# A change to a kernel

A Trainium2 kernel in raw Bass. Each change is traced through the code before it is run; then its result is given, and at the end why.

## The inputs

The reference program's inputs, by name, type and shape:

~~~text
x: float32 [32, 128, 128]
ctx_2048: float32 [32, 77, 256]
mask_BxS2_if0: int32 [32, 77]
g_xattn: float32 [2]
g_ffn: float32 [2]
L0_xattn_Wq: float32 [128, 1024]
L0_xattn_Wkv: float32 [256, 2048]
L0_xattn_null_kv: float32 [2, 64]
L0_xattn_Wout: float32 [1024, 128]
L0_xattn_ln_scale: float32 [128]
L0_xattn_ln_bias: float32 [128]
L0_ffn_w1: float32 [512, 128]
L0_ffn_conv_w: float32 [512, 1, 3]
L0_ffn_conv_b: float32 [512]
L0_ffn_w2: float32 [128, 512]
L1_xattn_W_in: float32 [128, 128]
L1_xattn_b_in: float32 [128]
L1_xattn_g_res: float32 [128]
L1_xattn_g_init: float32 [256]
L1_ffn_Wg: float32 [128, 8]
L1_ffn_W1: float32 [8, 128, 512]
L1_ffn_b1: float32 [8, 512]
L1_ffn_W2: float32 [8, 512, 128]
L1_ffn_b2: float32 [8, 128]
~~~

## The kernel

This version passes the check below. Parts that the changes do not touch are left out, as marked.

~~~python
from contextlib import ExitStack
import numpy as np
import concourse.bass as bass
from concourse import mybir
F32 = mybir.dt.float32
F32R = mybir.dt.float32r
BF16 = mybir.dt.bfloat16
I32 = mybir.dt.int32
U32 = mybir.dt.uint32
ALU = mybir.AluOpType
ACT = mybir.ActivationFunctionType
AX = mybir.AxisListType
MAGIC = 1.5 * 2.0**23
LN_EPS = 1e-5
XATTN_EPS = 1e-6
QUANT_FLOOR = 1e-5
PATCH_CLIP = 65536.0
def need(eng, sem, count):
    if isinstance(count, int) and count <= 0:
        return
    eng.wait_ge(sem, count)
def chain(eng, sem, count):
    done = [0]
    def link(ins, wait=need):
        done[0] += 1
        ins.then_inc(sem, 1)
        wait(eng, sem, count + done[0])
    return link
def build(nc, a, out):
    B, S, D = a["x"].shape
    J, C = a["ctx_2048"].shape[1:]
    INNER = a["L0_xattn_Wq"].shape[1]
    DH = a["L0_xattn_null_kv"].shape[1]
    H = INNER // DH
    F = a["L0_ffn_w1"].shape[0]
    E = a["L1_ffn_Wg"].shape[1]
    FF = a["L1_ffn_W1"].shape[2]
    assert S == 128 and D == 128 and C == 256 and DH == 64 and B % 4 == 0
    GB = 4
    NG = B // GB
    QH = H // 4
    JN = J + 1
    CC = C // 128
    FC = F // 128
    FFC = FF // 128
    SCALE = DH**-0.5
    CAP = B * S + 128
    TILES = 2 * B * S // 128 + E
    PADS = 2 * E
    DX = D + 1
    POWERS = 12
    CT_LAST = 4 * (NG - 2) + 3 + 8 + 1
# ... lines 53 to 57 left out
    with ctx:
        def sb(name, shape, dtype=F32):
            return ctx.enter_context(nc.sbuf_tensor(name, shape, dtype))
        def sem(name):
            return ctx.enter_context(nc.semaphore(name))
        x_res = sb("x_res", [128, B, D])
        G = sb("G", [128, 2, GB, H, JN])
# ... lines 65 to 76 left out
        before = sb("before", [128, 128], BF16)
        ones_bf = sb("ones_bf", [128, 128], BF16)
        ident = sb("ident", [128, 128])
# ... lines 80 to 108 left out
        V = sb("V", [JN, 2, H, DH + 1])
# ... lines 110 to 153 left out
        row_f = sb("row_f", [128, 2])
        row_out = sb("row_out", [128, 4, 1], U32)
        pad_row = sb("pad_row", [1, E], I32)
        tile_no = sb("tile_no", [1, TILES])
        tile_at = sb("tile_at", [1, 2, TILES], I32)
        n_rows = sb("n_rows", [1, 4, E])
        best_all = sb("best_all", [128, B, 2])
        at_all = sb("at_all", [128, B, 2])
        flat = G[:, :, :, :, :].rearrange("p a b h j -> p (a b h j)")
        taken = [0]
        def part(n):
            taken[0] += n
            assert taken[0] <= 2 * GB * H * JN
            return flat[:, taken[0] - n:taken[0]]
        wq = part(INNER)
        wk = part(CC * INNER).rearrange("p (c n) -> p c n", c=CC)
        wqT = part(INNER).rearrange("p (h d) -> p h d", d=D)
        wkT = part(CC * INNER).rearrange("p (h c) -> p h c", c=C)
        w1 = part(FC * D).rearrange("p (c d) -> p c d", c=FC)
        w2 = part(F)
        wtap = part(FC * 3 * D).rearrange("p (c t d) -> p c t d", c=FC, t=3)
        w_in = part(D)
        w2t = part(F // 2).bitcast(BF16)
        eW1 = flat[:, 0:E * FF].rearrange("p (e f) -> p e f", e=E)
        b2r = flat[:, 2 * E * FF:2 * E * FF + E * D].rearrange("p (e d) -> p e d", e=E)
        eW2 = flat[:, E * FF:2 * E * FF].rearrange("p (e c d) -> p e c d", e=E, c=FFC)
        wv = ffn[:, :, :].rearrange("p (c a) n -> p c (a n)", c=CC)
        eq = attnT[:, :, :, :].rearrange("p a c s -> p (a c s)")[:, 0:16 * J].bitcast(BF16).rearrange(
            "p (t j) -> p t j", t=32)
        at_most = ffn[0:1, :, :].rearrange("p a n -> p (a n)")[:, 0:TILES * E].rearrange("p (t e) -> p t e", e=E)
        at_most_n = ffn[0:1, :, :].rearrange("p a n -> p (a n)")[:, TILES * E:2 * TILES * E].rearrange("p (t e) -> p t e", e=E)
        tile_f = ffn[0:1, :, :].rearrange("p a n -> p (a n)")[:, 2 * TILES * E:2 * TILES * E + 6 * TILES].rearrange("p (i t) -> p i t", i=6)
        len_i = sb("len_i", [128, J], I32)
        len_f = sb("len_f", [128, J])
        len_sum = sb("len_sum", [128, J])
        len_wrap = sb("len_wrap", [128, J])
        token_no = sb("token_no", [128, 32])
        edge = sb("edge", [128, 32])
        edges = sb("edges", [B, S])
        edge_sum = sb("edge_sum", [B, S])
        zero_row = sb("zero_row", [128, 128])
        plug = sb("plug", [B, S], BF16)
        with ExitStack() as first:
            def weights(name, shape):
                return first.enter_context(nc.sbuf_tensor(name, shape, F32R))
            A_hi = weights("A_hi", [128, CC, H, D])
            A_lo = weights("A_lo", [128, CC, H, D])
            wv_hi = weights("wv_hi", [128, CC, INNER])
        eb1 = sb("eb1", [128, E, FF])
        xt = sb("xt", [128, 4, DX])
        xtT = sb("xtT", [128, 2, 128])
        hb = sb("hb", [128, 2, FF])
        hbT = sb("hbT", [128, 2, FFC, 128])
        ye = sb("ye", [128, 4, D])
        pads = sb("pads", [128, PADS, DX])
        yg = pads[:, :, :].rearrange("p t d -> p (t d)")[:, 0:4 * GB * D].rearrange("p (i b k d) -> p i b k d", i=2, b=GB, k=2)
        bank = [ctx.enter_context(nc.psum_tensor(f"bank{i}", [128, 512], F32)) for i in range(8)]
        SC, PT, AV, YH, GC, VO, T1, T2 = bank
        edge_d = nc.dram_tensor("edge_d", (B, S), F32, kind="Internal").ap()
        xe_d = nc.dram_tensor("xe_d", (E * CAP + 128 * E, DX), F32, kind="Internal").ap()
        ye_d = nc.dram_tensor("ye_d", (2 * B * S + 128 * PADS, D), F32, kind="Internal").ap()
        plug_d = nc.dram_tensor("plug_d", (B, S), BF16, kind="Internal").ap()
        ld_names = ["wq", "wk", "x0", "x1", "wv", "wout", "len", "small", "row", "edge", "plug_st", "plug", "moe"]
        ld = {n: sem(f"loaded_{n}") for n in ld_names}
        ld_rows = [sem(f"loaded_rows{i}") for i in range(2)]
        ld_patch = [sem(f"loaded_patch{i}") for i in range(2)]
        prep_pe = sem("prep_pe")
# ... lines 221 to 227 left out
        wsum_ready = sem("wsum_ready")
        wtap_ready = sem("wtap_ready")
        w2t_ready = sem("w2t_ready")
        gates_ready = sem("gates_ready")
        shift_ready = sem("shift_ready")
        main_ready = sem("main_ready")
        names = """s_done pT_done av_done oT_done G_done V_done xT_done conv_done qT_done w2_done hT_done
            T3_done L1_done T4_done gate_done dep_done cT_done y_done
            exp_ready oT_ready pT_ready G_ready xThi_ready T3_ready cThi_ready hT_ready tanh_ready qT_ready xsT_ready
            norm_ready sub_ready V_ready h1_ready h3_ready xTlo_ready cTlo_ready pick_ready conv_ready z_ready
            xq_ready x3_ready x4_ready xs_ready hp_ready dep_ready gate_taken y_taken x2_ready
            st1 st2 st3 st4 sty stc rs1 rs2 rs3 rs4 rsy rsc q_ready xb_ready cv_ready
            c_soft c_norm c_y c_st c_h2 c_conv c_gate c_pool1 c_pool2 c_pool3 c_pool4 c_pooly c_poolc
            g_exp stored c_moe moe_sum mask_ready pos_done pos_taken row_ready so_far_ready c_row
            scattered0 scattered1 n_done rows_known tiles_known padded xt_in0 xt_in1 xt_in2 xt_in3 xT_out xT_in
            h_out hb_in hbT_out hbT_in y_out ye_in ye_st0 ye_st1 ye_st2 ye_st3 pads_ready id_ready out_id got0 got1""".split()
        m = {n: sem(n) for n in names}
        raw_sem = [sem(f"raw_{n}") for n in ("y", "x", "x2", "x3", "x4", "c")]
        def valid(b, n=B):
            return not isinstance(b, int) or 0 <= b < n
        def apart(eng, sem, count):
            if isinstance(count, int) and count <= 0:
                return
            if not isinstance(count, int):
                at = counts[eng.engine]
                eng.reg_mov(at, count)
                count = at
            eng.wait_ge(main_ready, 1)
            eng.wait_ge(sem, count)
        def pad_experts(eng, experts):
            eng.wait_ge(m["rows_known"], 1)
            for e in experts:
                at = eng.value_load(pad_row[0:1, e:e + 1], min_val=0, max_val=E * CAP - 128)
                eng.dma_start(xe_d[bass.ds(at, 128), :], pads[:, e, :]).then_inc(m["padded"], 16)
        def expert(eng, i, j):
            at = tile_at[0:1, 1, i:i + 1] if isinstance(i, int) else tile_at[0:1, 1, bass.ds(i, 1)]
            e = eng.value_load(at, min_val=0, max_val=E - 1)
            eng.reg_mov(experts[eng.engine][j % 4], e)
            return e
        def expert_before(eng, j):
            return eng.snap(experts[eng.engine][(j - 2) % 4], min_val=0, max_val=E - 1)
        def G_banks(g):
            return (GC, SC, PT, AV) if isinstance(g, int) and g < 0 else (GC,)
        def upto(n, last):
            return min(n, last) if isinstance(n, int) else n
        def back(b, q, k, d):
            return b + (q - d) // 4, (q - d) % 4, (k + (q - d) // 4) % 4
        def program(eng, slot):
            def group(g):
                for j in range(16):
                    slot(g, j // 4, j % 4, 4 * g + j // 4, 16 * g + j)
            for g in (-2, -1, 0, 1):
                group(g)
            with eng.Fori(2, NG - 1) as g:
                group(g)
            for g in (NG - 1, NG):
                group(g)
# ... lines 285 to 288 left out
        SMALL = 17
        LEN_LOADS = 4
        NULL_LOADS = 4
        @block.sync
        def _(sp):
# ... lines 294 to 304 left out
            for dst, src in (
                (tap_gain[:, :, :], a["L0_ffn_conv_w"].rearrange("(c p) o t -> p c (o t)", p=128)),
                (gates[:, 0:2], a["g_xattn"].partition_broadcast(128)),
                (gates[:, 2:4], a["g_ffn"].partition_broadcast(128)),
                (w_in, a["L1_xattn_W_in"]),
                (g_res[:, :], a["L1_xattn_g_res"].rearrange("(p o) -> p o", o=1)),
                (ln_gain[:, :], a["L0_xattn_ln_scale"].partition_broadcast(128)),
                (ln_shift[:, :], a["L0_xattn_ln_bias"].partition_broadcast(128)),
                (w_gate[:, :], a["L1_ffn_Wg"]),
                (conv_b[:, :], a["L0_ffn_conv_b"].partition_broadcast(128)),
                (b_in[:, :], a["L1_xattn_b_in"].partition_broadcast(J)),
                (g_init[:, :], a["L1_xattn_g_init"][0:D].partition_broadcast(J)),
            ):
                sp.dma_start(dst, src).then_inc(ld["small"], 16)
# ... lines 319 to 329 left out
            sp.dma_start(plug_d, plug[:, :]).then_inc(ld["plug_st"], 16)
            sp.wait_ge(ld["plug_st"], 16)
            sp.dma_start(plug_rows[:, :, :], plug_d.partition_broadcast(J)).then_inc(ld["plug"], 16)
            def slot(g, k, q, b, s):
                if q == 0:
                    if not isinstance(b, int) or 0 <= b + 9 < CT_LAST:
                        need(sp, m["cT_done"], b + 8)
                        sp.dma_start(rows[:, (k + 1) % 2, :], a["ctx_2048"][(b + 9) % B]).then_inc(ld_rows[(k + 1) % 2], 16)
                    if valid(b - 1):
                        need(sp, m["hp_ready"], b - 2)
                        sp.dma_start(patch[:, (k + 1) % 2, :], a["ctx_2048"][b - 1]).then_inc(ld_patch[(k + 1) % 2], 16)
            program(sp, slot)
            for i in range(2):
                sp.wait_ge(ld_rows[i], 16 * ((CT_LAST + 2 - i) // 2))
            sp.wait_ge(m["s_done"], 4 * B)
            sp.dma_start(eW1, a["L1_ffn_W1"].rearrange("e p f -> p e f")).then_inc(ld["moe"], 16)
            sp.dma_start(eW2, a["L1_ffn_W2"].rearrange("e (c p) d -> p e c d", p=128)).then_inc(ld["moe"], 16)
            sp.dma_start(b2r, a["L1_ffn_b2"].partition_broadcast(128)).then_inc(ld["moe"], 16)
            sp.wait_ge(m["G_done"], 16 * NG)
            sp.dma_start(eb1[:, :, :], a["L1_ffn_b1"].partition_broadcast(128)).then_inc(ld["moe"], 16)
            sp.wait_ge(m["pads_ready"], 2)
            sp.dma_start(xe_d[E * CAP:E * CAP + 128 * E, :].rearrange("(t p) d -> p t d", p=128), pads[:, E:PADS, :])\
                .then_inc(m["padded"], 16)
            pad_experts(sp, range(0, E // 2))
            for i in range(2):
                sp.wait_ge(m[f"scattered{i}"], 16 * B)
            sp.wait_ge(m["tiles_known"], 1)
            sp.wait_ge(m["padded"], 16 * (E + 1))
            def load_tile(u, j):
                at = sp.value_load(tile_at[0:1, 0, bass.ds(4 * u + j, 1)], min_val=0, max_val=E * CAP + 128 * (E - 1))
                sp.dma_start(xt[:, j, :], xe_d[bass.ds(at, 128), :]).then_inc(m[f"xt_in{j}"], 16)
            for j in range(4):
                load_tile(0, j)
            with sp.Fori(1, TILES // 4) as u:
                for j in range(4):
                    sp.wait_ge(m["xT_out"], 4 * u - 3 + j)
                    sp.wait_ge(m["out_id"], 4 * u - 3 + j)
                    load_tile(u, j)
            out_v = out.rearrange("(t b) s d -> t s b d", b=GB)
            with sp.Fori(0, NG) as t:
                sp.wait_ge(m["moe_sum"], 2 * GB * (t + 1))
                sp.dma_start(out_v[t], x_res[:, bass.ds(GB * t, GB), :]).then_inc(m["stored"], 16)
            sp.wait_ge(m["stored"], 16 * NG)
        @block.gpsimd
        def _(pool):
            pool.memset(nullk[:, :], 0.0).then_inc(prep_pool, 1)
            pool.memset(V[:, :, :, :], 1.0).then_inc(prep_pool, 1)
            pool.memset(ident[:, :], 0.0).then_inc(prep_pool, 1)
            pool.memset(ones[:, :], 1.0).then_inc(prep_pool, 1)
            pool.memset(half[:, :], -0.5).then_inc(prep_pool, 1)
# ... lines 380 to 384 left out
            step = chain(pool, prep_pool, 9)
            step(pool.affine_select(out=ident[:, :], in_=ident[:, :], compare_op=ALU.not_equal, fill=1.0, base=0,
                                    pattern=[[-1, 128]], channel_multiplier=1))
            for i in range(4):
# ... lines 389 to 410 left out
            def rstd(b, var, root, ready, sem_c, src, eps, stat):
                apart(pool, stat, b + 1)
                step = chain(pool, sem_c, b)
                step(pool.tensor_scalar(var[:, :], src, eps, None, ALU.add))
                pool.tensor_tensor(root[:, :], var[:, :], half[0:root.shape[0], :], ALU.pow).then_inc(ready, 1)
            def slot(g, k, q, b, s):
                if isinstance(b, int) and b == B + 1 and q == 0:
                    pool.wait_ge(m["V_done"], 4 * B)
                    pool.wait_ge(m["G_done"], 16 * NG)
                    pool.memset(pads[:, :, :], 0.0).then_inc(m["pads_ready"], 1)
                    pool.wait_ge(m["pads_ready"], 1)
                    pool.iota(pads[:, :, D], pattern=[[128, PADS]], base=2 * B * S, channel_multiplier=1,
                              allow_small_or_imprecise_dtypes=True).then_inc(m["pads_ready"], 1)
                if q == 0:
                    if valid(b - 2):
# ... lines 426 to 474 left out
            def put(u, j):
                i = 4 * u + j
                apart(pool, m["ye_in"], i + 1)
                apart(pool, m["out_id"], i + 1)
                pool.indirect_dma_start(ye_d, bass.IndirectOffsetOnAxis(ap=row_out[:, j, :], axis=0), ye[:, j, :], None)\
                    .then_inc(m[f"ye_st{j}"], 16)
            for j in range(4):
                put(0, j)
# ... lines 483 to 485 left out
            for j in range(4):
                pool.wait_ge(m[f"ye_st{j}"], 16 * (TILES // 4))
        JOBS = 21
        A_JOBS = range(6, 14)
        TAP_JOBS = range(17, 20)
        def a_job(n):
            r = (n - 6) % 4
            return (n - 6) // 4, 8 * (r // 2) + r % 2
        def low_parts(n):
            return sum(j in A_JOBS or j in TAP_JOBS for j in range(n))
        @block.tensor
        def _(pe):
# ... lines 498 to 547 left out
            def split3(o, w_hi, w_lo, x_hi, x_lo, first, last):
                pe.matmul(o, w_lo, x_hi, start=first, stop=False)
                pe.matmul(o, w_hi, x_lo, start=False, stop=False)
                return pe.matmul(o, w_hi, x_hi, start=False, stop=last)
            def slot(g, k, q, b, s):
                if q == 3 and valid(b - 4):
# ... lines 554 to 556 left out
                    pe.matmul(AV[:, 264:264 + E], before[:, :], mask[:, :], start=True, stop=False)
                    pe.matmul(AV[:, 264:264 + E], ones_bf[:, :], so_far[:, :], start=False, stop=True).then_inc(m["pos_done"], 1)
                if valid(s - 2, 4 * B):
                    t = s - 2
# ... lines 561 to 572 left out
                if valid(b):
# ... lines 574 to 576 left out
                    pe.matmul(SC[:, 0:QH * JN], hT[:, k % 2, :],
                              G[:, g % 2, k, QH * q:QH * q + QH, :].rearrange("p h j -> p (h j)"),
                              start=True, stop=True).then_inc(m["s_done"], 1)
                if valid(b + 1):
                    need(pe, m["cv_ready"], 2 * (b + 2))
# ... lines 582 to 588 left out
                if q == 1 and valid(b - 4):
                    need(pe, m["xs_ready"], b - 3)
                    need(pe, m["x4_ready"], b - 3)
                    pe.transpose(T2[:, 0:S], xs[:, k % 2, 0, 0:D], ident[:, :]).then_inc(m["T4_done"], 1)
                if q == 1 and valid(b - 3):
                    need(pe, m["qT_ready"], b - 2)
# ... lines 595 to 597 left out
                if q == 2 and valid(b - 2):
                    need(pe, m["xq_ready"], b - 1)
                    need(pe, m["x3_ready"], b - 2)
                    pe.transpose(T1[:, 0:S], xq[:, :], ident[:, :]).then_inc(m["xT_done"], 1)
                if q == 3:
                    if valid(b - 3):
# ... lines 604 to 606 left out
                        pe.matmul(T2[:, 0:D], h3T[:, :], w_inT[:, :], start=True, stop=False)
                        pe.matmul(T2[:, 0:D], pick[:, :], dep[:, :], start=False, stop=True).then_inc(m["L1_done"], 1)
                    if valid(b - 2):
                        need(pe, m["hp_ready"], b - 1)
                        need(pe, m["conv_ready"], b - 1)
                        pe.matmul(T1[0:J, 0:D], scanT[:, :], hp[:, :], start=True, stop=True).then_inc(m["dep_done"], 1)
                if valid(s - 1, 4 * B):
                    t = s - 1
# ... lines 615 to 620 left out
                if valid(g + 1, NG):
# ... lines 622 to 627 left out
                    for c in range(CC):
                        mm = split3(to[:, 0:GB * J], A_hi[:, c, h, :], A_lo[:, c, h, :],
                                    ctxT_hi[:, (g + 1) % 2, c, :], ctxT_lo[:, (g + 1) % 2, c, :], c == 0, c == CC - 1)
                    mm.then_inc(m["G_done"], 1)
                if q == 0 and valid(b - 3):
                    need(pe, m["q_ready"], b - 2)
# ... lines 634 to 637 left out
                if q == 1:
                    if valid(b - 4):
                        need(pe, m["xsT_ready"], b - 3)
                        pe.matmul(T2[:, 0:E], xsT[:, :], w_gate[:, :], start=True, stop=True).then_inc(m["gate_done"], 1)
                    if not isinstance(b, int) or 0 <= b + 8 < CT_LAST:
                        need(pe, ld_rows[k % 2], 16 * (2 * g + (k + 8) // 2 + 1))
# ... lines 644 to 650 left out
                if q == 2:
                    if valid(b + 1):
# ... lines 653 to 655 left out
                        need(pe, m["y_taken"], b - 1)
                        pe.transpose(YH[:, 0:S], h1[:, :], ident[:, :]).then_inc(m["hT_done"], 1)
                    if valid(b - 2):
                        need(pe, m["xThi_ready"], b - 1)
# ... lines 660 to 664 left out
                    if valid(b - 3):
                        need(pe, m["h3_ready"], b - 2)
                        need(pe, m["gate_taken"], b - 3)
                        pe.transpose(T2[:, 0:S], h3[:, :], ident[:, :]).then_inc(m["T3_done"], 1)
                if q == 3 and valid(b - 1):
                    need(pe, m["oT_ready"], 4 * b)
# ... lines 671 to 674 left out
                                       start=(i == 0), stop=(i == INNER // 128 - 1))
                    mm.then_inc(m["y_done"], 1)
                if valid(s - 3, 4 * B):
                    t = s - 3
                    bt, qt, kt = back(b, q, k, 3)
                    need(pe, m["norm_ready"], t + 1)
                    need(pe, m["oT_ready"], t)
                    need(pe, m["V_ready"], upto(s + 5, 4 * B))
                    for i in range(2):
                        mm = pe.transpose(VO[:, 256 + 128 * i:384 + 128 * i], attn[:, qt % 2, 128 * i:128 * i + 128], ident[:, :])
                    mm.then_inc(m["oT_done"], 1)
            program(pe, slot)
            pe.wait_ge(m["so_far_ready"], B)
            pe.wait_ge(m["pos_taken"], B)
            pe.matmul(AV[:, 264:264 + E], ones_bf[:, :], so_far[:, :], start=True, stop=True).then_inc(m["n_done"], 1)
            pe.wait_ge(ld["moe"], 64)
            pe.wait_ge(m["tiles_known"], 1)
            def transpose_rows(i, j):
                pe.wait_ge(m[f"xt_in{j % 4}"], 4 * (i - j % 4) + 16)
                need(pe, m["xT_in"], i - 1)
                pe.transpose(bank[j % 2][:, 0:128], xt[:, j % 4, 0:D], ident[:, :]).then_inc(m["xT_out"], 1)
            def tile(i, j, n=TILES):
                if valid(i, n):
                    e = expert(pe, i, j)
                    pe.wait_ge(m["xT_in"], i + 1)
                    need(pe, m["hb_in"], i - 1)
                    pe.matmul(bank[2 + j % 2][:, :], xtT[:, j % 2, :], eW1[:, e, :], start=True, stop=True)\
                        .then_inc(m["h_out"], 1)
                if valid(i + 1, n):
                    transpose_rows(i + 1, j + 1)
                if valid(i - 2, n):
                    w = eW2[:, expert_before(pe, j), :, :]
                    pe.wait_ge(m["hbT_in"], i - 1)
                    need(pe, m["ye_in"], i - 3)
                    for c in range(FFC):
                        mm = pe.matmul(bank[6 + j % 2][:, 0:D], hbT[:, j % 2, c, :], w[:, c, :], start=(c == 0), stop=(c == FFC - 1))
                    mm.then_inc(m["y_out"], 1)
                if valid(i - 1, n):
                    pe.wait_ge(m["hb_in"], i)
                    need(pe, m["hbT_in"], i - 2)
                    for c in range(FFC):
                        mm = pe.transpose(bank[4 + (j + 1) % 2][:, 128 * c:128 * c + 128], hb[:, (j + 1) % 2, 128 * c:128 * c + 128], ident[:, :])
                    mm.then_inc(m["hbT_out"], 1)
            transpose_rows(0, 0)
            for j in range(4):
                tile(j, j)
            with pe.Fori(1, TILES // 4 - 1) as u:
                for j in range(4):
                    tile(4 * u + j, j)
            for j in range(6):
                tile(TILES - 4 + j, j)
        @block.scalar
        def _(act):
            for i in range(LEN_LOADS):
                act.dma_start(len_i[B * i:B * i + B, :], a["mask_BxS2_if0"]).then_inc(ld["len"], 16)
            act.dma_start(w1, a["L0_ffn_w1"].rearrange("(c p) d -> p c d", p=128)).then_inc(ld["small"], 16)
            act.dma_start(w2, a["L0_ffn_w2"]).then_inc(ld["small"], 16)
            for n in range(JOBS):
                b8 = bank[n % 8]
                act.wait_ge(prep_pe, n + 1)
                if n < 2:
                    ins = act.activation(wqT[:, 4 * n:4 * n + 4, :].rearrange("p h d -> p (h d)"), b8[:, :], ACT.Copy, scale=SCALE)
                elif n < 6:
                    ins = act.activation(wkT[:, 2 * (n - 2):2 * (n - 2) + 2, :].rearrange("p h c -> p (h c)"), b8[:, :], ACT.Copy)
                elif n < 14:
                    c, h0 = a_job(n)
                    ins = act.activation(A_hi[:, c, h0:h0 + 7:2, :], b8[:, :].rearrange("p (h d) -> p h d", h=4), ACT.Copy)
                elif n == 14:
                    ins = act.activation(gnull[:, :], b8[:, 0:H], ACT.Copy)
                elif n == 15:
                    ins = act.activation(wmean[:, :], b8[:, 0:2], ACT.Copy, scale=1.0 / (F * D))
                elif n == 16:
                    ins = act.activation(w_inT[:, :], b8[:, 0:128], ACT.Copy, scale=g_res[:, :])
                elif n < 20:
                    ins = act.activation(tap_hi[:, n - 17, :], b8[:, :], ACT.Copy)
                else:
                    ins = act.activation(w2q[:, :, :].rearrange("p c d -> p (c d)"), b8[:, 0:256].bitcast(BF16), ACT.Copy)
                ins.then_inc(prep_act, 1)
                if n == 13:
                    act.wait_ge(ld["wv"], 16)
# ... lines 755 to 758 left out
            def slot(g, k, q, b, s):
# ... lines 760 to 791 left out
                if valid(s - 1, 4 * B):
# ... lines 793 to 796 left out
                    act.activation(probsT[:, qt % 2, :, :].rearrange("p h s -> p (h s)"), PT[0:JN, :], ACT.Copy)\
                        .then_inc(m["pT_ready"], 1)
                if valid(g + 1, NG):
                    h = 4 * k + q
                    n = 16 * (g + 1) + h
                    need(act, m["G_done"], n + 1)
                    need(act, m["s_done"], 16 * g)
                    act.activation(G[:, (g + 1) % 2, :, h, 0:J], G_banks(g)[h % len(G_banks(g))][:, 0:GB * J].rearrange("p (b j) -> p b j", b=GB), ACT.Copy)\
                        .then_inc(m["G_ready"], 1)
                if q == 0 and valid(b - 3):
                    need(act, m["qT_done"], b - 2)
                    need(act, m["w2_done"], b - 3)
                    act.activation(q3T[:, :, :].rearrange("p c s -> p (c s)"), T1[:, 0:256].bitcast(BF16), ACT.Copy)\
                        .then_inc(m["qT_ready"], 1)
                if q == 1 and (not isinstance(b, int) or 0 <= b + 8 < CT_LAST):
                    need(act, m["cT_done"], b + 9)
                    need(act, m["G_done"], 16 * (g + 1))
                    need(act, m["cv_ready"], upto(2 * (b + 1), 2 * B))
                    act.activation(ctxT_hi[:, g % 2, :, k * J:k * J + J], YH[:, 0:CC * J].rearrange("p (c j) -> p c j", c=CC), ACT.Copy)\
# ... lines 816 to 820 left out
                        act.activation(hT[:, (k + 1) % 2, :], YH[:, 0:S], ACT.Copy).then_inc(m["hT_ready"], 1)
                    if valid(b - 3):
                        need(act, m["T3_done"], b - 2)
                        need(act, m["L1_done"], b - 3)
                        act.activation(h3T[:, :], T2[:, 0:S], ACT.Copy).then_inc(m["T3_ready"], 1)
            program(act, slot)
            act.wait_ge(m["c_moe"], 1)
            act.activation(gp[:, 1, :], gp[:, 0, :], ACT.Exp).then_inc(m["g_exp"], 1)
            act.wait_ge(m["pads_ready"], 2)
            pad_experts(act, range(E // 2, E))
            def tile(i, j, n=TILES):
                if valid(i, n):
                    act.wait_ge(m["xT_out"], i + 1)
                    need(act, m["h_out"], i - 1)
                    act.activation(xtT[:, j % 2, :], bank[j % 2][:, 0:128], ACT.Copy).then_inc(m["xT_in"], 1)
                if valid(i - 2, n):
                    act.wait_ge(m["hbT_out"], i - 1)
                    need(act, m["y_out"], i - 3)
                    act.activation(hbT[:, j % 2, :, :].rearrange("p c t -> p (c t)"), bank[4 + j % 2][:, :], ACT.Relu)\
                        .then_inc(m["hbT_in"], 1)
            for j in range(4):
                tile(j, j)
            with act.Fori(1, TILES // 4) as u:
                for j in range(4):
                    tile(4 * u + j, j)
            for j in range(2):
                tile(TILES + j, j)
            for j in range(4):
                act.wait_ge(m[f"ye_st{j}"], 16 * (TILES // 4))
            y_v = ye_d[0:2 * B * S, :].rearrange("(t b p k) d -> t p b k d", b=GB, p=S, k=2)
            for i in range(2):
                act.dma_start(yg[:, i, :, :, :], y_v[i]).then_inc(m[f"got{i}"], 16)
            with act.Fori(1, NG // 2) as u:
                for i in range(2):
                    act.wait_ge(m["moe_sum"], 2 * GB * (2 * u + i - 1))
                    act.dma_start(yg[:, i, :, :, :], y_v[2 * u + i]).then_inc(m[f"got{i}"], 16)
        @block.vector
        def _(dve):
            step = chain(dve, prep_chain, 0)
            dve.wait_ge(ld["len"], 16 * LEN_LOADS)
            dve.wait_ge(prep_pool, 16)
            step(dve.tensor_scalar(len_f[:, :], len_i[:, :], PATCH_CLIP, -PATCH_CLIP, ALU.min, ALU.max))
# ... lines 863 to 869 left out
            dve.wait_ge(ld["small"], 16 * SMALL)
            dve.tensor_reduce(wsum[:, 0:1], w1, AX.XY, ALU.add, apply_absolute_value=True).then_inc(wsum_ready, 1)
            dve.tensor_reduce(wsum[:, 1:2], w2, AX.X, ALU.add, apply_absolute_value=True).then_inc(wsum_ready, 1)
            for n in A_JOBS:
                c, h0 = a_job(n)
                dve.wait_ge(prep_act, n + 1)
                dve.tensor_tensor(A_lo[:, c, h0:h0 + 7:2, :], bank[n % 8][:, :].rearrange("p (h d) -> p h d", h=4),
                                  A_hi[:, c, h0:h0 + 7:2, :].bitcast(F32), ALU.subtract).then_inc(prep_dve, 1)
            dve.wait_ge(ld["row"], 16)
# ... lines 879 to 903 left out
            for i in range(2):
                ins = dve.tensor_copy(G[:, i, :, :, J], gnull[:, :].unsqueeze(1).broadcast_to([128, GB, H]))
            ins.then_inc(main_ready, 1)
            dve.wait_ge(ld["x0"], 16)
            dve.wait_ge(ld["x1"], 16)
            dve.wait_ge(ld["plug"], 16)
            dve.wait_ge(prep_pool, 17)
            def stats(b, src, raw, ready, written=None):
                if written:
                    apart(dve, written, b + 1)
                dve.bn_stats(raw[:, :], src).then_inc(ready, 1)
            def moments(b, raw, mv, ready, done):
                apart(dve, ready, b + 1)
                dve.bn_aggr(mv[:, :], raw[:, :]).then_inc(done, 1)
            def norm_by(dst, src, mv, root):
                return dve.tensor_scalar(dst, src, mv[:, 0:1], root[:, 0:1], ALU.subtract, ALU.mult)
            def slot(g, k, q, b, s):
# ... lines 921 to 948 left out
                if q == 0:
# ... lines 950 to 969 left out
                    if valid(b - 4):
                        dve.tensor_copy(xs[:, k % 2, :, D], result_row[:, b - 4, :]).then_inc(m["id_ready"], 1)
                    if valid(b - 2):
                        stats(b - 2, x_res[:, b - 2, :], raw2, raw_sem[2], m["x2_ready"])
# ... lines 974 to 1086 left out
            n = [0]
            def row(ins):
                n[0] += 1
                ins.then_inc(m["c_moe"], 1)
                dve.wait_ge(m["c_moe"], n[0])
            row(dve.tensor_tensor(gp[:, 0, :], best_all[:, :, 1], best_all[:, :, 0], ALU.subtract))
# ... lines 1093 to 1100 left out
            dve.wait_ge(m["q_ready"], B)
            dve.wait_ge(m["G_done"], 16 * NG)
            dve.wait_ge(m["V_done"], 4 * B)
            no_of = tile_no[:, :].unsqueeze(2).broadcast_to([1, TILES, E])
            row(dve.tensor_tensor(at_most, n_rows[0:1, 3, :].unsqueeze(1).broadcast_to([1, TILES, E]), no_of, ALU.is_le))
            row(dve.tensor_reduce(tile_f[:, 0, :], at_most, AX.X, ALU.add))
            row(dve.tensor_tensor(at_most_n, at_most, n_rows[0:1, 2, :].unsqueeze(1).broadcast_to([1, TILES, E]), ALU.mult))
            row(dve.tensor_reduce(tile_f[:, 1, :], at_most_n, AX.X, ALU.add))
            row(dve.tensor_tensor(tile_f[:, 2, :], tile_no[:, :], tile_f[:, 1, :], ALU.subtract))
            row(dve.tensor_scalar(tile_f[:, 3, :], tile_f[:, 0, :], float(CAP), None, ALU.mult))
            row(dve.scalar_tensor_tensor(tile_f[:, 4, :], tile_f[:, 2, :], 128.0, tile_f[:, 3, :], ALU.mult, ALU.add))
            row(dve.tensor_copy(tile_at[:, 0, :], tile_f[:, 4, :]))
            dve.tensor_scalar(tile_at[:, 1, :], tile_f[:, 0, :], float(E - 1), None, ALU.min).then_inc(m["tiles_known"], 1)
            dve.wait_ge(m["tiles_known"], 1)
            dve.wait_ge(m["g_exp"], 1)
            row(dve.tensor_scalar(gp[:, 2, :], gp[:, 1, :], 1.0, None, ALU.add))
            row(dve.reciprocal(gp[:, 3, :], gp[:, 2, :]))
            row(dve.tensor_scalar(gp[:, 3, :], gp[:, 3, :], gates[:, 3:4], None, ALU.mult))
            row(dve.tensor_tensor(gp[:, 4, :], gp[:, 1, :], gp[:, 3, :], ALU.mult))
            dve.wait_ge(ld["moe"], 64)
            def tile(i, j, n=TILES):
                if valid(i, n):
                    e = expert(dve, i, j)
                    dve.wait_ge(m["h_out"], i + 1)
                    need(dve, m["hbT_out"], i - 1)
                    dve.tensor_tensor(hb[:, j % 2, :], bank[2 + j % 2][:, :], eb1[:, e, :], ALU.add).then_inc(m["hb_in"], 1)
                    need(dve, m[f"ye_st{j % 4}"], 4 * (i - j % 4))
                    dve.tensor_copy(row_out[:, j % 4, :], xt[:, j % 4, D:DX]).then_inc(m["out_id"], 1)
                if valid(i - 2, n):
                    e = expert_before(dve, j)
                    dve.wait_ge(m["y_out"], i - 1)
                    if not isinstance(i, int) or i >= 6:
                        dve.wait_ge(m[f"ye_st{(j + 2) % 4}"], 4 * (i - 2 - (j + 2) % 4) if isinstance(i, int) else 4 * (i - j) + (-16 + 16 * (j // 2)))
                    dve.tensor_tensor(ye[:, (j + 2) % 4, :], bank[6 + j % 2][:, 0:D], b2r[:, e, :], ALU.add).then_inc(m["ye_in"], 1)
            for j in range(8):
                tile(j, j)
            with dve.Fori(2, TILES // 4) as u:
                for j in range(4):
                    tile(4 * u + j, j)
            for j in range(2):
                tile(TILES + j, j)
            def add(u, i):
                t = 2 * u + i
                dve.wait_ge(m[f"got{i}"], 16 * (u + 1))
                for kk in range(2):
                    for jb in range(GB):
                        x_at = x_res[:, GB * t + jb, :]
                        dve.scalar_tensor_tensor(x_at, yg[:, i, jb, kk, :], gp[:, 3 + kk, bass.ds(GB * t + jb, 1)],
                                                 x_at, ALU.mult, ALU.add).then_inc(m["moe_sum"], 1)
                    dve.wait_ge(m["moe_sum"], 2 * GB * t + GB * (kk + 1))
            with dve.Fori(0, NG // 2) as u:
                for i in range(2):
                    add(u, i)
_INS = ["x", "ctx_2048", "mask_BxS2_if0", "g_xattn", "g_ffn", "L0_xattn_Wq", "L0_xattn_Wkv", "L0_xattn_null_kv",
        "L0_xattn_Wout", "L0_xattn_ln_scale", "L0_xattn_ln_bias", "L0_ffn_w1", "L0_ffn_conv_w", "L0_ffn_conv_b",
        "L0_ffn_w2", "L1_xattn_W_in", "L1_xattn_b_in", "L1_xattn_g_res", "L1_xattn_g_init", "L1_ffn_Wg", "L1_ffn_W1",
        "L1_ffn_b1", "L1_ffn_W2", "L1_ffn_b2"]
def kernel(**inputs):
    import concourse.bacc as bacc
    from concourse.bass_utils import run_bass_kernel_spmd
    nc = bacc.Bacc("TRN2", target_bir_lowering=False, num_devices=1)
    arrays, handles = {}, {}
    for name in _INS:
        arr = np.ascontiguousarray(inputs[name])
        arrays[name] = arr
        handles[name] = nc.dram_tensor(name, arr.shape, mybir.dt.from_np(arr.dtype), kind="ExternalInput").ap()
    out = nc.dram_tensor("out", arrays["x"].shape, F32, kind="ExternalOutput").ap()
# ... lines 1168 to 1171 left out
~~~

## The check

Each version is built for the chip and then run in the instruction-level simulator with its race detector on. The run must end, and the outputs must be finite and agree with the reference within bounds. A version can fail by a data race, a semaphore race, a deadlock, NaN or inf, wrong values, a read of memory that it has not written, or a refusal by the build. The simulator fills memory that was never written with NaN and refuses most reads of bytes that still belong to an earlier tile. The race detector takes semaphore waits and drains, with what follows from them, as order. Queue order serves between TensorE's matmuls and transposes, except in the row-tile case below; on another engine it does not order a compute instruction's write after an earlier compute instruction's read, whatever the distance. It also counts as data races, when nothing orders them, two engines on one PSUM bank and 32-partition quadrant, reads included; two matmuls from different row tiles of one tiling mode into one bank and quadrant; and two Pool instructions in which different Q7 cores both read or both write the same 16 partitions, the cores being counted from each operand's start partition. A wait on an engine's compute instruction covers its earlier compute instructions. Most reads of SBUF or PSUM bytes last written under another tensor's name are refused, padding included.

## Change 1, to the kernel above

~~~diff
--- before.py
+++ after.py
@@ -174,9 +174,9 @@
         wtap = part(FC * 3 * D).rearrange("p (c t d) -> p c t d", c=FC, t=3)
         w_in = part(D)
         w2t = part(F // 2).bitcast(BF16)
-        eW1 = flat[:, 0:E * FF].rearrange("p (e f) -> p e f", e=E)
-        b2r = flat[:, 2 * E * FF:2 * E * FF + E * D].rearrange("p (e d) -> p e d", e=E)
-        eW2 = flat[:, E * FF:2 * E * FF].rearrange("p (e c d) -> p e c d", e=E, c=FFC)
+        eW1 = flat[:, 0:E * (FF + FFC)].rearrange("p (e f) -> p e f", e=E)
+        b2r = flat[:, E * (2 * FF + FFC):E * (2 * FF + FFC + D)].rearrange("p (e d) -> p e d", e=E)
+        eW2 = flat[:, E * (FF + FFC):E * (2 * FF + FFC)].rearrange("p (e c d) -> p e c d", e=E, c=FFC)
         wv = ffn[:, :, :].rearrange("p (c a) n -> p c (a n)", c=CC)
         eq = attnT[:, :, :, :].rearrange("p a c s -> p (a c s)")[:, 0:16 * J].bitcast(BF16).rearrange(
             "p (t j) -> p t j", t=32)
@@ -199,10 +199,9 @@
             A_hi = weights("A_hi", [128, CC, H, D])
             A_lo = weights("A_lo", [128, CC, H, D])
             wv_hi = weights("wv_hi", [128, CC, INNER])
-        eb1 = sb("eb1", [128, E, FF])
+        w1_now = sb("w1_now", [128, 2, FF + FFC])
         xt = sb("xt", [128, 4, DX])
         xtT = sb("xtT", [128, 2, 128])
-        hb = sb("hb", [128, 2, FF])
         hbT = sb("hbT", [128, 2, FFC, 128])
         ye = sb("ye", [128, 4, D])
         pads = sb("pads", [128, PADS, DX])
@@ -240,7 +239,7 @@
             c_soft c_norm c_y c_st c_h2 c_conv c_gate c_pool1 c_pool2 c_pool3 c_pool4 c_pooly c_poolc
             g_exp stored c_moe moe_sum mask_ready pos_done pos_taken row_ready so_far_ready c_row
             scattered0 scattered1 n_done rows_known tiles_known padded xt_in0 xt_in1 xt_in2 xt_in3 xT_out xT_in
-            h_out hb_in hbT_out hbT_in y_out ye_in ye_st0 ye_st1 ye_st2 ye_st3 pads_ready id_ready out_id got0 got1""".split()
+            h_out w1_in hbT_in y_out ye_in ye_st0 ye_st1 ye_st2 ye_st3 pads_ready id_ready out_id got0 got1""".split()
         m = {n: sem(n) for n in names}
         raw_sem = [sem(f"raw_{n}") for n in ("y", "x", "x2", "x3", "x4", "c")]
         def valid(b, n=B):
@@ -342,11 +341,12 @@
             for i in range(2):
                 sp.wait_ge(ld_rows[i], 16 * ((CT_LAST + 2 - i) // 2))
             sp.wait_ge(m["s_done"], 4 * B)
-            sp.dma_start(eW1, a["L1_ffn_W1"].rearrange("e p f -> p e f")).then_inc(ld["moe"], 16)
+            sp.dma_start(eW1[:, :, 0:FF], a["L1_ffn_W1"].rearrange("e p f -> p e f")).then_inc(ld["moe"], 16)
             sp.dma_start(eW2, a["L1_ffn_W2"].rearrange("e (c p) d -> p e c d", p=128)).then_inc(ld["moe"], 16)
             sp.dma_start(b2r, a["L1_ffn_b2"].partition_broadcast(128)).then_inc(ld["moe"], 16)
-            sp.wait_ge(m["G_done"], 16 * NG)
-            sp.dma_start(eb1[:, :, :], a["L1_ffn_b1"].partition_broadcast(128)).then_inc(ld["moe"], 16)
+            for e in range(E):
+                sp.dma_start(eW1[:, e, FF:FF + FFC], a["L1_ffn_b1"][e].rearrange("(c p) -> p c", p=128),
+                             allow_slow_non_contiguous=True).then_inc(ld["moe"], 16)
             sp.wait_ge(m["pads_ready"], 2)
             sp.dma_start(xe_d[E * CAP:E * CAP + 128 * E, :].rearrange("(t p) d -> p t d", p=128), pads[:, E:PADS, :])\
                 .then_inc(m["padded"], 16)
@@ -687,7 +687,7 @@
             pe.wait_ge(m["so_far_ready"], B)
             pe.wait_ge(m["pos_taken"], B)
             pe.matmul(AV[:, 264:264 + E], ones_bf[:, :], so_far[:, :], start=True, stop=True).then_inc(m["n_done"], 1)
-            pe.wait_ge(ld["moe"], 64)
+            pe.wait_ge(ld["moe"], 16 * (3 + E))
             pe.wait_ge(m["tiles_known"], 1)
             def transpose_rows(i, j):
                 pe.wait_ge(m[f"xt_in{j % 4}"], 4 * (i - j % 4) + 16)
@@ -695,11 +695,13 @@
                 pe.transpose(bank[j % 2][:, 0:128], xt[:, j % 4, 0:D], ident[:, :]).then_inc(m["xT_out"], 1)
             def tile(i, j, n=TILES):
                 if valid(i, n):
-                    e = expert(pe, i, j)
                     pe.wait_ge(m["xT_in"], i + 1)
-                    need(pe, m["hb_in"], i - 1)
-                    pe.matmul(bank[2 + j % 2][:, :], xtT[:, j % 2, :], eW1[:, e, :], start=True, stop=True)\
-                        .then_inc(m["h_out"], 1)
+                    pe.wait_ge(m["w1_in"], i + 1)
+                    need(pe, m["hbT_in"], i - 1)
+                    for c in range(FFC):
+                        mm = pe.matmul(bank[2 + j % 2][:, 128 * c:128 * c + 128], w1_now[:, j % 2, 128 * c:128 * c + 128],
+                                       xtT[:, j % 2, :], start=True, stop=True)
+                    mm.then_inc(m["h_out"], 1)
                 if valid(i + 1, n):
                     transpose_rows(i + 1, j + 1)
                 if valid(i - 2, n):
@@ -709,12 +711,8 @@
                     for c in range(FFC):
                         mm = pe.matmul(bank[6 + j % 2][:, 0:D], hbT[:, j % 2, c, :], w[:, c, :], start=(c == 0), stop=(c == FFC - 1))
                     mm.then_inc(m["y_out"], 1)
-                if valid(i - 1, n):
-                    pe.wait_ge(m["hb_in"], i)
-                    need(pe, m["hbT_in"], i - 2)
-                    for c in range(FFC):
-                        mm = pe.transpose(bank[4 + (j + 1) % 2][:, 128 * c:128 * c + 128], hb[:, (j + 1) % 2, 128 * c:128 * c + 128], ident[:, :])
-                    mm.then_inc(m["hbT_out"], 1)
+                if valid(i, n):
+                    expert(pe, i, j)
             transpose_rows(0, 0)
             for j in range(4):
                 tile(j, j)
@@ -833,18 +831,20 @@
                     act.wait_ge(m["xT_out"], i + 1)
                     need(act, m["h_out"], i - 1)
                     act.activation(xtT[:, j % 2, :], bank[j % 2][:, 0:128], ACT.Copy).then_inc(m["xT_in"], 1)
-                if valid(i - 2, n):
-                    act.wait_ge(m["hbT_out"], i - 1)
-                    need(act, m["y_out"], i - 3)
-                    act.activation(hbT[:, j % 2, :, :].rearrange("p c t -> p (c t)"), bank[4 + j % 2][:, :], ACT.Relu)\
-                        .then_inc(m["hbT_in"], 1)
+                if valid(i - 1, n):
+                    act.wait_ge(m["h_out"], i)
+                    act.wait_ge(m["w1_in"], i)
+                    need(act, m["y_out"], i - 2)
+                    for c in range(FFC):
+                        ins = act.activation(hbT[:, (j + 1) % 2, c, :], bank[2 + (j + 1) % 2][:, 128 * c:128 * c + 128], ACT.Relu,
+                                             bias=w1_now[:, (j + 1) % 2, FF + c:FF + c + 1])
+                    ins.then_inc(m["hbT_in"], 1)
             for j in range(4):
                 tile(j, j)
             with act.Fori(1, TILES // 4) as u:
                 for j in range(4):
                     tile(4 * u + j, j)
-            for j in range(2):
-                tile(TILES + j, j)
+            tile(TILES, 0)
             for j in range(4):
                 act.wait_ge(m[f"ye_st{j}"], 16 * (TILES // 4))
             y_v = ye_d[0:2 * B * S, :].rearrange("(t b p k) d -> t p b k d", b=GB, p=S, k=2)
@@ -1117,28 +1117,34 @@
             row(dve.reciprocal(gp[:, 3, :], gp[:, 2, :]))
             row(dve.tensor_scalar(gp[:, 3, :], gp[:, 3, :], gates[:, 3:4], None, ALU.mult))
             row(dve.tensor_tensor(gp[:, 4, :], gp[:, 1, :], gp[:, 3, :], ALU.mult))
-            dve.wait_ge(ld["moe"], 64)
+            dve.wait_ge(ld["moe"], 16 * (3 + E))
+            def take_weight(i, j):
+                e = expert(dve, i, j)
+                need(dve, m["h_out"], i - 1)
+                need(dve, m["hbT_in"], i - 1)
+                dve.tensor_copy(w1_now[:, j % 2, :], eW1[:, e, :]).then_inc(m["w1_in"], 1)
             def tile(i, j, n=TILES):
-                if valid(i, n):
-                    e = expert(dve, i, j)
-                    dve.wait_ge(m["h_out"], i + 1)
-                    need(dve, m["hbT_out"], i - 1)
-                    dve.tensor_tensor(hb[:, j % 2, :], bank[2 + j % 2][:, :], eb1[:, e, :], ALU.add).then_inc(m["hb_in"], 1)
-                    need(dve, m[f"ye_st{j % 4}"], 4 * (i - j % 4))
-                    dve.tensor_copy(row_out[:, j % 4, :], xt[:, j % 4, D:DX]).then_inc(m["out_id"], 1)
+                if valid(i + 1, n):
+                    take_weight(i + 1, j + 1)
                 if valid(i - 2, n):
                     e = expert_before(dve, j)
                     dve.wait_ge(m["y_out"], i - 1)
                     if not isinstance(i, int) or i >= 6:
                         dve.wait_ge(m[f"ye_st{(j + 2) % 4}"], 4 * (i - 2 - (j + 2) % 4) if isinstance(i, int) else 4 * (i - j) + (-16 + 16 * (j // 2)))
                     dve.tensor_tensor(ye[:, (j + 2) % 4, :], bank[6 + j % 2][:, 0:D], b2r[:, e, :], ALU.add).then_inc(m["ye_in"], 1)
+                if valid(i - 1, n):
+                    dve.wait_ge(m["xT_out"], i)
+                    if not isinstance(i, int) or i >= 5:
+                        dve.wait_ge(m[f"ye_st{(j + 3) % 4}"], 4 * (i - 1 - (j + 3) % 4) if isinstance(i, int) else 4 * (i - j) - (16 if j == 0 else 0))
+                    dve.tensor_copy(row_out[:, (j + 3) % 4, :], xt[:, (j + 3) % 4, D:DX]).then_inc(m["out_id"], 1)
+            take_weight(0, 0)
             for j in range(8):
                 tile(j, j)
-            with dve.Fori(2, TILES // 4) as u:
+            with dve.Fori(2, TILES // 4 - 1) as u:
                 for j in range(4):
                     tile(4 * u + j, j)
-            for j in range(2):
-                tile(TILES + j, j)
+            for j in range(6):
+                tile(TILES - 4 + j, j)
             def add(u, i):
                 t = 2 * u + i
                 dve.wait_ge(m[f"got{i}"], 16 * (u + 1))
~~~

### Trace

1. Hunks in order.
 - Views: `eW1`, `eW2`, `b2r` are re-cut in `flat` (tensor G), with a row of FF+FFC per expert.
 - SBUF: `eb1` and `hb` go; `w1_now` [128, 2, FF+FFC] comes; `xt`, `xtT`, `hbT`, `ye`, `pads` move lower.
 - Semaphores: `hb_in` and `hbT_out` go, `w1_in` comes.
 - SP: W1 goes into 0:FF; E bias loads go into FF:FF+FFC; the `G_done` wait goes.
 - PE: the h product is made transposed in banks 2/3; the transposes into banks 4/5 go; `ld["moe"]` is waited to 16*(3+E); `expert` moves to the end of a tile.
 - ACT: FFC Relus with a bias, one tile late; the tail is one tile.
 - DVE: `take_weight` one tile ahead; the `row_out` copy one tile late; loop and tail bounds change.

2. Views. One bank holds the old h, so FF=512 and FFC=4. `eW1` takes 516E, `eW2` 512E (E*FFC*D), `b2r` 128E: contiguous, no overlap, end at 1156E against 1152E before. Does that fit G's 2*GB*H*JN = 128*JN? `yg` needs 2048 ≤ 2E*129, so E≥8. With E=8 the end is 9248, so JN≥73 is needed. By the inputs list J=77, so JN=78. The `part` sum (INNER 1024, and F=512 from the 512 bf16 of `q3T`) is 9088, so JN≥71. Only JN of 71 or 72 would fail; JN=78 fits.

3. Memory of the freed weights. `A_hi`, `A_lo`, `wv_hi` take 16384+16384+8192 bytes. The new tensors over them take 4128+2064+1024+4096+2048+8256 = 21616 for E=8, less than before. Who writes first?
 - `w1_now`: DVE, after `dve.wait_ge(m["G_done"], 16 * NG)` and `V_done`.
 - `ye`: DVE, later still.
 - `pads`: Pool, after its waits on `V_done` and `G_done`.
 - `xt`: SP, after `padded`, which follows `pads_ready`.
 - `xtT`, `hbT`: ACT, after `xT_out`, which follows `xt_in`.
 
 So the early PE reads of the weights are all covered. Earlier ACT and DVE uses of A_hi and A_lo fed those PE products.

4. SP's removed `G_done`. It guarded `eb1`, which lay over the weights. The biases now land in G, whose last reads are the score matmuls; `sp.wait_ge(m["s_done"], 4 * B)` stands before all these loads. The DMAs write disjoint columns. 3+E DMAs give 16*(3+E), and both waiters ask for exactly that total, so no partial count matters. Every one of the 516 columns is written before `take_weight` reads it. The bias source is 128 by 4 elements of 4 bytes: slow, 512 descriptors. The flag `allow_slow_non_contiguous` is a builder matter that is not shown elsewhere.

5. Arithmetic. `lhsT` = `w1_now` [d, 128 f], `rhs` = `xtT` [d, tokens], so the output is [f, tokens] in columns 128c. W2's view is `(c p)`, so chunk c, partition p is f=128c+p; the bias view `(c p) -> p c` matches, and a per-partition [128,1] bias is what ACT takes. Each of four matmuls has start=True in one bank: the Trainium skill's PSUM page says that this clears bits, not data, and nothing accumulates across them, so four single-matmul groups keep their results. All operands are fp32; the engine/memory pairs are legal.

6. Slot reuse at tile i.
 - `w1_now` slot i%2: overwritten after `h_out`≥i-1 (matmuls of i-2) and `hbT_in`≥i-1 (bias reads of i-2).
 - Bank 2+i%2: PE waits `hbT_in`≥i-1, so the Relus of i-2 are done. The Relu of i-1 reads the other bank.
 - `hbT` slot (i-1)%2: ACT waits `y_out`≥i-2, so the y product of i-3 is done.
 - `xtT`: `h_out`≥i-1 covers i-2.
 - The increments sit on the last of FFC instructions, which cover the earlier ones.
 - ACT reading `w1_now` waits `w1_in`≥i for tile i-1.

7. First use of banks 2/3 after the main loop. PE has waited `tiles_known` (all earlier DVE) and `xT_in`≥1 (earlier ACT). Ordered.

8. `row_out` and `xt`. The copy for i-1 waits `xT_out`≥i; PE's transpose had waited `xt_in`, so the data is there. SP reloads tile 4u+j after `out_id`≥4u-3+j, which covers tile 4u+j-4. `row_out` reuse: i=5 is tile 4, slot 0, wait 4*(4-0)=16, one put. For i=4u, tile 4u-1 is slot 3 and u-1 puts are done: 16u-16 matches. For j≥1, 16u matches. In the tail i=TILES, j=4 gives slot 3, right. Is the shared `ye_st` met by one put at a time? put(i) waits `out_id`≥i+1, and that copy waited for put(i-4), so yes.

9. Deadlock, first trips. `take_weight(0)` and `take_weight(1)` wait for nothing. PE tile 0 gives `h_out` 1 and transposes tile 1; ACT tile 1 gives `hbT_in` 1; DVE tile 1 takes weight 2 and gives `out_id` 1. PE tile 3 transposes tile 4 and needs the reload, which needs `out_id`≥1 from DVE tile 1: present. In general:
 - PE tile i needs `w1_in`≥i+1 from DVE tile i-1, `hbT_in`≥i-1 from ACT tile i-1, `out_id`≥i-2 from DVE tile i-2 and `ye_in`≥i-3 from DVE tile i-2.
 - ACT tile i needs PE tile i-1 only (`xT_out` i+1, `h_out` i, `y_out` i-2), and `w1_in`≥i.
 - DVE tile i needs `hbT_in`≥i from ACT tile i and `y_out`≥i-1 from PE tile i, whose weight came one tile before.
 - Pool's put(i-5), needed by `row_out` in DVE tile i, needs `ye_in`≥i-4 from DVE tile i-3.
 
 No cycle closes.

10. Experts. DVE tile i sets register (j+1)%4 and reads (j-2)%4, distinct; four registers hold i-2 to i+1. PE sets j%4 at the end of tile i and reads it at i+2. DVE loops: static 0–7, Fori 8 to TILES-5, static TILES-4 to TILES+1. The dynamic index peaks at TILES-4. The removed semaphores have no printed user left. ACT's last tile(TILES, 0) treats tile TILES-1 in slot 1, which is odd as it should be.

11. Weighing. No printed line gives a race, a cycle, a stale read or a wrong index. The riskiest new access is `w1_now`, read by two engines and rewritten by a third; `need(dve, m["h_out"], i - 1)` with `need(dve, m["hbT_in"], i - 1)` closes it. The residual doubt is the builder's flag. The forecast is a pass.

Verdict before the run: it passes the check (chance of passing: 87 in 100).

### Result

The version passed the check.

## Why change 1 passed

A near version failed with a data race:

~~~text
RaceCondition: Single-core race (core 0)
WRITE(hbT) without proper synchronization with prior op READ(hbT) which is PE instruction #4236, but this WRITE is only synchronized with PE instructions through #4235.
Prior Instruction I-5946 :  PE Matmult out=[dt.float32@bank6_set:[[512, 128], [1, 128]]] in=[dt.float32@G_set:R[PE_tmp_5944][[9984, 128], [1, 128]], dt.float32@hbT_set:[[1024, 128], [1, 128]]] start_tensor_calc=True stop_tensor_calc=False tile_size=(128, 128) tile_position=(0, 0) 
[cut]
~~~

From that version to this one:

~~~diff
--- before.py
+++ after.py
@@ -835,5 +835,5 @@
                     act.wait_ge(m["h_out"], i)
                     act.wait_ge(m["w1_in"], i)
-                    need(act, m["y_out"], i - 3)
+                    need(act, m["y_out"], i - 2)
                     for c in range(FFC):
                         ins = act.activation(hbT[:, (j + 1) % 2, c, :], bank[2 + (j + 1) % 2][:, 128 * c:128 * c + 128], ACT.Relu,
@@ -1125,8 +1125,4 @@
                 dve.tensor_copy(w1_now[:, j % 2, :], eW1[:, e, :]).then_inc(m["w1_in"], 1)
             def tile(i, j, n=TILES):
-                if valid(i, n):
-                    dve.wait_ge(m["xT_out"], i + 1)
-                    need(dve, m[f"ye_st{j % 4}"], 4 * (i - j % 4))
-                    dve.tensor_copy(row_out[:, j % 4, :], xt[:, j % 4, D:DX]).then_inc(m["out_id"], 1)
                 if valid(i + 1, n):
                     take_weight(i + 1, j + 1)
@@ -1137,4 +1133,9 @@
                         dve.wait_ge(m[f"ye_st{(j + 2) % 4}"], 4 * (i - 2 - (j + 2) % 4) if isinstance(i, int) else 4 * (i - j) + (-16 + 16 * (j // 2)))
                     dve.tensor_tensor(ye[:, (j + 2) % 4, :], bank[6 + j % 2][:, 0:D], b2r[:, e, :], ALU.add).then_inc(m["ye_in"], 1)
+                if valid(i - 1, n):
+                    dve.wait_ge(m["xT_out"], i)
+                    if not isinstance(i, int) or i >= 5:
+                        dve.wait_ge(m[f"ye_st{(j + 3) % 4}"], 4 * (i - 1 - (j + 3) % 4) if isinstance(i, int) else 4 * (i - j) - (16 if j == 0 else 0))
+                    dve.tensor_copy(row_out[:, (j + 3) % 4, :], xt[:, (j + 3) % 4, D:DX]).then_inc(m["out_id"], 1)
             take_weight(0, 0)
             for j in range(8):
~~~

The easiest break was the two-slot `hbT`. At tile i the Relus overwrite slot `(j + 1) % 2`, last read by the second product of tile i-3. That product's final matmul raises `y_out` to i-2, so `need(act, m["y_out"], i - 2)` is the exact count.

The near version asked for `i - 3`, which covers only tile i-4. ACT's other PE waits stop just short. In PE's tile i-1 the order is h matmuls, transpose of tile i, product of i-3. `act.wait_ge(m["xT_out"], i + 1)` covers the transpose, and the product's first matmul comes next. That fits "PE instruction #4236" against "only synchronized with PE instructions through #4235". The named matmul starts and does not stop, reads `hbT` and writes bank6: it is the product's c = 0.

The rule is the check's: a write after another engine's read needs a semaphore wait that covers that read. The Trainium skill's overview page likewise says that engines run in parallel and synchronize only through semaphores.

The other lines that differ move the `row_out` copy one tile later. Both placements have matching `xT_out` and `ye_st` counts, so they do not explain the message; that move alone was not run.

On a chip. No chip run of this version is shown, and a pass in the simulator leaves that open.

The trace in hindsight. The forecast was right. Step 6 decided it: "ACT waits `y_out`≥i-2, so the y product of i-3 is done" is the very count that the near version lacks.



Step 2's fit is confirmed. The near run's message gives G a row of 9984 elements, so 128*JN = 9984 and JN = 78; the views end at 1156*8 = 9248. `yg` needs E of at least 8, and 1156*9 = 10404 would not fit, so E is 8. Step 4's doubt over `allow_slow_non_contiguous` is settled by the build. Steps 3, 4 and 7 lean partly on left-out main-loop lines. Step 9's list for PE leaves out `xT_in`≥i+1 from ACT tile i; that wait closes no cycle, since ACT tile i waits only for PE tile i-1 and, through `w1_in`≥i, for DVE tile i-2.

To carry over. When a stage between engines is delayed by a tile, recompute for each double-buffered slot which tile's reader used it last and the count its final instruction gives; a wait one lower can leave exactly that reader uncovered.
